# A change to a kernel

A Trainium2 kernel in raw Bass. Each change is traced through the code before it is run; then its result is given, and at the end why.

## The inputs

From the reference program:

~~~python
kernel_name = 'mk_perceiver_d2_seqx_r2_5f44da'
~~~

The reference program's inputs, by name, type and shape:

~~~text
x: float32 [1, 256, 512]
ctx_1024: float32 [1, 25088, 512]
L0_xattn_W: float32 [512, 1024]
L0_xattn_b: float32 [512]
L0_attn_Wqkv: float32 [1536, 512]
L0_attn_bqkv: float32 [1536]
L0_attn_Wo: float32 [512, 512]
L0_attn_bo: float32 [512]
L0_ffn_gate_w: float32 [16, 512]
L0_ffn_gate_bias: float32 [16]
L0_ffn_w1: float32 [16, 384, 512]
L0_ffn_w2: float32 [16, 512, 384]
L0_ffn_w3: float32 [16, 384, 512]
L0_ffn_ws1: float32 [384, 512]
L0_ffn_ws2: float32 [512, 384]
L0_ffn_ws3: float32 [384, 512]
L1_xattn_Wq: float32 [512, 512]
L1_xattn_bq: float32 [512]
L1_xattn_Wk: float32 [512, 512]
L1_xattn_bk: float32 [512]
L1_xattn_Wv: float32 [512, 512]
L1_xattn_bv: float32 [512]
L1_xattn_Wo: float32 [512, 512]
L1_xattn_bo: float32 [512]
L1_attn_w_qkv: float32 [512, 1536]
L1_attn_b_qkv: float32 [1536]
L1_attn_w_o: float32 [512, 512]
L1_attn_b_o: float32 [512]
L1_ffn_gate_w: float32 [512, 8]
L1_ffn_gate_b: float32 [8]
L1_ffn_w1: float32 [8, 512, 2048]
L1_ffn_b1: float32 [8, 2048]
L1_ffn_w2: float32 [8, 2048, 512]
L1_ffn_b2: float32 [8, 512]
L1_ffn_ln_g: float32 [512]
L1_ffn_ln_b: float32 [512]
~~~

## The kernel

This version passes the check below. Parts that the changes do not touch are left out, as marked.

~~~python
from contextlib import ExitStack
import numpy as np
import concourse.bass as bass
from concourse import mybir
P = 128
F32 = mybir.dt.float32
F32R = mybir.dt.float32r
ALU = mybir.AluOpType
ACT = mybir.ActivationFunctionType
AX = mybir.AxisListType
D = 512
NC = 4
NCTX = 25088
GT = 256
NG = NCTX // GT
NT = NCTX // P
NCH = 4 * NT
NST = (NG - 2) // 3
NPAIR = NG // 2
H = 16
SCALE = float(1.0 / np.sqrt(np.float32(32.0)))
NEG = -1.0e30
C_L0Q, C_L0K, C_L1XQ, C_L1XK, C_L1AQ, C_L1AK = 0, 4, 8, 12, 16, 20
# ... lines 24 to 29 stand in the diff
UP_PASSES = ((0, 0), (1, 0), (0, 1))
SEMAPHORES = """
d_x d_bc d_wkv d_bi0 d_bi1 d_bi2 d_bi3 d_c0 d_c1 d_c2 d_c3 d_v0 d_v1 d_v2 d_v3 d_v4 d_v5
d_l0x d_wa d_f0 d_f1 d_g0 d_raw0 d_raw1 d_raw2 d_wx d_wo d_s0 d_s1 d_q d_u0 d_u1 d_wl
d_p0 d_p1 d_p2 d_ln d_b2 d_b1 d_out
dve_seq pool_seq const ln_var ln_rstd ln_xn turned xt_dve xt_act
wkv_hi wv_dve wv_pool wk_pool sums early_hi early_lo early_mm early_out p1_mm x_bias mean_rhs mean_mm x_mean
qk_mm qk_out av_mm av_out x_abias sc_mm sc_max sc_exp sc_rcp diag turn_mm turn_out amix_mm amix_out ao_mm x_attn
f0_xs f0_xs_act f0_hi f0_lo f0_plo f0_up f0_silu f0_mul f0_hhi f0_hlo f0_dn f0_acc gate_mm gate_sig gate_comb
ctx_hi ctx_lo kp_mm k_hi k_lo kr_out kr_hi kr_lo q_mm q_out q_split vp_mm v_out s_mm s_max s_exp s_rcp vs mix_mm ot_dve ot_act xo_mm x_xo x_xbias
f1_xs f1_xs_act f1_hi f1_lo f1_plo f1_up f1_gelu f1_hhi f1_hlo f1_dn f1_acc g1_mm g1_sub g1_exp g1_comb g1_turn g1_pt b2_mm b2_out f1_half x_lnb y_out
""".split()
class Tally:
    def __init__(self, sem):
        self.sem, self.n = sem, 0
    def up(self, by=1):
        self.n += by
        return by
class Waits:
    def __init__(self, e, sems):
        self.e, self.sems, self.passed = e, sems, {}
    def wait_ge(self, name, value):
        if self.passed.get(name, 0) < value:
            self.passed[name] = value
            self.e.wait_ge(self.sems[name], value)
def pair_v(n):
    return [2 * q + j for q in range(NST) for j in range(2) if (3 * q + 2) // 2 == n]
def v_tile(n):
    return 6 * (n // 4) + n % 4
def v_count(t):
    return 4 * (t // 6) + t % 6 + 1 if t % 6 < 4 else 0
# ... lines 61 to 68 stand in the diff
    return ("f1_plo", 2 * h + 2) if n == 0 else ("f1_lo", 4 * (n - 1) + 2 * h + 2)
def build(nc, a):
    ctx = ExitStack()
    with ctx:
        def sb(name, shape, dt=F32, over=None):
            return (over or ctx).enter_context(nc.sbuf_tensor(name, shape, dt))
        X = sb("X", [P, 2, D])
        XT = sb("XT", [P, NC, 256])
        BI = sb("BI", [P, 4, D])
        BC = sb("BC", [P, 24])
        ident = sb("ident", [P, P])
        mask0 = sb("mask0", [P, 384])
        mask1 = sb("mask1", [P, 256])
        lt = sb("lt", [P, 256])
        st = sb("st", [P, 2, 6])
        mv = sb("mv", [P, 2, 2])
        rstd = sb("rstd", [P, 2])
        half = sb("half", [P, 2])
        small = sb("small", [P, 1024])
        PB = ctx.enter_context(nc.psum_tensor("PB", [P, 8, 512], F32))
        vscr = nc.dram_tensor("v_scr", (2 * NST, P, D), F32, kind="Internal").ap()
        def bank(b, o=0, n=512):
            return PB[:, b, o:o + n]
        kv_life, ffn_life, life = ExitStack(), ExitStack(), ExitStack()
        WKV = sb("WKV", [P, 4, NC, D], F32R, kv_life)
        RAW = sb("RAW", [P, 3, NC * GT], over=kv_life)
        WF = sb("WF", [P, 2, 3, 1536], over=ffn_life)
        W0 = sb("W0", [P, 4096], over=life)
        AR = sb("AR", [P, 12288], over=life)
        early = ExitStack()
        CS = sb("CS", [P, 3, 2, NC, GT], F32R, early)
        early.close()
        WA = sb("WA", [P, 8192], over=life)
        life.close()
        life = ExitStack()
        WS = sb("WS", [P, 2, 3, 2, 1536], F32R, life)
# ... lines 105 to 118 left out
        OT = sb("OT", [P, NC, 256], over=life)
# ... lines 120 to 122 left out
        WO = sb("WO", [P, NC, D], over=life)
# ... lines 124 to 138 left out
        S = {name: ctx.enter_context(nc.semaphore(name)) for name in SEMAPHORES}
# ... lines 140 to 145 left out
        class Attention:
            def __init__(self, u, W, A, PT, cq, ck, rv, ro, d_w, mask, blocks, roll):
                NB = len(blocks)
                self.u, self.cq, self.ck, self.rv, self.ro, self.d_w = u, cq, ck, rv, ro, d_w
                self.mask, self.blocks, self.roll, self.NB, self.W = mask, blocks, roll, NB, 128 * NB
# ... lines 151 to 166 left out
        attn = [
# ... lines 168 to 174 left out
        xns = [XN0, attn[0].XN, XNF, XNX, attn[1].XN, XNM]
# ... lines 176 to 183 left out
        def k_done(g, part):
            return (("k_hi", "k_lo")[part], 4 * g + 4) if g < 2 else (("kr_hi", "kr_lo")[part], 4 * (g - 2) + 4)
# ... lines 186 to 200 left out
        def sync_program(e):
            w = Waits(e, S)
            def load_bias(r):
                s = BSLOT[r]
                e.dma_start(BI[:, s, :], a["brow"][r:r + 1, :].to_broadcast([P, D])).then_inc(S[f"d_bi{s}"], 16)
# ... lines 206 to 220 left out
            e.dma_start(X[:, :, :], a["x"]).then_inc(S["d_x"], 16)
# ... lines 222 to 244 left out
            w.wait_ge("x_abias", 2)
# ... lines 246 to 262 left out
            def stack_k(g):
                if g >= 2:
                    w.wait_ge("s_mm", 16 * (g - 2) + 16)
                for part in range(2):
                    w.wait_ge(*k_done(g, part))
                    for s in range(4):
                        for q in (part, part + 2):
                            e.dma_start(
                                STK[32 * q:32 * q + 32, g % 2, s, :, :].bitcast(F32),
                                KHL[32 * s:32 * s + 32, g % 2, part, :, :].bitcast(F32)).then_inc(S[f"d_s{g % 2}"], 16)
# ... lines 273 to 284 left out
            for k in range(NCH):
# ... lines 286 to 289 left out
                if c == 0 and (t + 2) % 6 in (4, 5) and t + 2 < NT:
                    fetch_v(t + 2)
                if k % 8 == 5 and g + 6 < NG:
                    load_ctx(g + 6)
                if k == 40:
                    w.wait_ge("d_q", 256)
                    e.dma_start(WO[:, :, :], a["l1x"][:, 2048:4096].rearrange("p (c n) -> p c n", c=NC)).then_inc(S["d_wo"], 16)
            def load_piece(n):
                if n >= 3:
                    w.wait_ge(*lo1(n - 3, 1))
                e.dma_start(RW[:, n % 3, :], a["l1f"][n]).then_inc(S[f"d_p{n % 3}"], 16)
            w.wait_ge("vp_mm", v_count(NT - 1))
            e.dma_start(WL, a["l1a"]).then_inc(S["d_wl"], 16)
            load_piece(0)
            w.wait_ge("av_mm", 4)
            load_piece(1)
            e.dma_start(LN[:, :, :], a["lngb"].unsqueeze(0).to_broadcast([P, 2, D])).then_inc(S["d_ln"], 16)
            e.dma_start(b2, a["b2"]).then_inc(S["d_b2"], 16)
            e.dma_start(MS[:, 512:680], a["l1g"]).then_inc(S["d_b1"], 16)
            w.wait_ge("ao_mm", 4)
            load_piece(2)
            for n in range(3, NPC):
                load_piece(n)
            for i in range(2):
                w.wait_ge("y_out", i + 1)
                e.dma_start(a["out"][:, i, :], X[:, i, :]).then_inc(S["d_out"], 16)
            w.wait_ge("d_out", 32)
        def tensor_program(e):
            w = Waits(e, S)
            def turn_x(u, b=0):
                w.wait_ge("const", 1)
                for i in range(2):
                    w.wait_ge("ln_xn", 2 * u + i + 1)
                    for c in range(NC):
                        m = e.transpose(bank(b + c // 2, 256 * (c % 2) + 128 * i, 128),
                                        xns[u][:, i, 128 * c:128 * c + 128], ident[:, :])
                        if i and c % 2:
# ... lines 327 to 335 stand in the diff
                    w.wait_ge("early_hi", q + 1)
                    if r >= 3:
                        w.wait_ge("early_out", r - 2)
                    for z, (xh, wh) in enumerate(PASSES):
                        if wh:
                            w.wait_ge("wv_dve", 3)
                            w.wait_ge("wv_pool", 1)
                        if xh:
                            w.wait_ge("early_lo", q + 1)
                        for c in range(NC):
                            w.wait_ge("wkv_hi", c + 1)
                            m = e.matmul(bank(5 + r % 3), CS[:, q % 3, xh, c, j:j + 128], WKV[:, 2 + wh, c, :],
                                         start=(z == 0 and c == 0), stop=(z == 2 and c == 3))
                    m.then_inc(S["early_mm"], 1)
                if n == 8:
                    turn_x(0)
            wait_xt(0)
            w.wait_ge("d_l0x", 16)
            for i in range(2):
                for c in range(NC):
                    m = e.matmul(bank(2 + i), XT[:, c, 128 * i:128 * i + 128], w0[:, 0, c, :],
                                 start=(c == 0), stop=(c == NC - 1))
                m.then_inc(S["p1_mm"], 1)
            w.wait_ge("mean_rhs", 1)
            for c in range(NC):
                m = e.matmul(bank(4), SBC[:, c, :], w0[:, 1, c, :], start=(c == 0), stop=(c == NC - 1))
            m.then_inc(S["mean_mm"], 1)
            def attention(A):
                u = A.u
                turn_x(1 + 3 * u)
                wait_xt(1 + 3 * u)
                w.wait_ge(A.d_w, 16)
                def project(c, qk):
                    z = 2 * c + qk
                    if z >= 2:
                        w.wait_ge("qk_out", 8 * u + z - 1)
                    o = 512 * qk + 128 * c
                    for k in range(NC):
                        m = e.matmul(bank(6 + qk, 0, 256), A.wq[:, k, o:o + 128], XT[:, k, :],
                                     start=(k == 0), stop=(k == NC - 1))
                    m.then_inc(S["qk_mm"], 1)
                def values(i):
                    w.wait_ge("qk_out", 8 * u + 7 + i)
                    for c in range(NC):
                        m = e.matmul(bank(6 + i), XT[:, c, 128 * i:128 * i + 128], A.wq[:, c, 1024:1536],
# ... lines 381 to 451 left out
            attention(attn[0])
# ... lines 453 to 487 left out
            for i in range(2):
                for c in range(NC):
                    m = e.matmul(bank(3, 16 * i, 16), XT[:, c, 128 * i:128 * i + 128], gw0[:, c, :],
# ... lines 491 to 506 left out
            def project_v(n, part):
                t = v_tile(n)
                g, j = t // 2, 128 * (t % 2)
                if part == 0:
                    w.wait_ge("ctx_lo", g + 1)
                    if n:
                        w.wait_ge("v_out", n)
                xh, wh = PASSES[part]
                for c in range(NC):
                    m = e.matmul(bank(5), CTX[:, g % 3, xh, c, j:j + 128], WKV[:, 2 + wh, c, :],
                                 start=(part == 0 and c == 0), stop=(part == 2 and c == 3))
                if part == 2:
                    m.then_inc(S["vp_mm"], 1)
            def scores(k, half):
                t, c = k // 4, k % 4
                g, j = t // 2, 128 * (t % 2)
                w.wait_ge(f"d_s{g % 2}", 256 * (g // 2 + 1))
                if k >= 2:
                    w.wait_ge("s_exp", 2 * (k - 2) + half + 1)
                for s in (2 * half, 2 * half + 1):
                    m = e.matmul(bank(2 * (k % 2) + half, 256 * (s % 2), 256), STK[:, g % 2, s, c, j:j + 128],
                                 QS[:, s, c, :], start=True, stop=True)
                m.then_inc(S["s_mm"], 1)
            def mix(k):
                t, c, b = k // 4, k % 4, k % RING
                w.wait_ge("vs", k + 1)
                for s in range(4):
                    m = e.matmul(
                        PB[32 * s:32 * s + 32, 6 + c // 2, 256 * (c % 2):256 * (c % 2) + 256],
                        VS[:, b, 32 * s:32 * s + 32], EE[:, b, s, :],
                        start=(t == 0 and c % 2 == 0), stop=(t == NT - 1), skip_group_check=True)
                m.then_inc(S["mix_mm"], 1)
            for ch, kb in enumerate(KBANK[0]):
                project_k(0, ch, kb)
            turn_x(3)
            wait_xt(3)
            w.wait_ge("d_wx", 16)
            for c4 in range(NC):
                for c in range(NC):
                    m = e.matmul(bank(2 + c4, 0, 256), wqx[:, c, 128 * c4:128 * c4 + 128], XT[:, c, :],
                                 start=(c == 0), stop=(c == NC - 1))
                m.then_inc(S["q_mm"], 1)
            for ch, kb in enumerate(KBANK[1]):
                w.wait_ge("q_out", ch)
                project_k(1, ch, kb)
            w.wait_ge("q_split", 1)
# ... lines 553 to 559 stand in the diff
                scores(k, 0)
                if due_k(k):
                    g, ch = due_k(k)
# ... lines 563 to 570 stand in the diff
                        mix(n)
# ... lines 572 to 583 stand in the diff
            def up1(n):
                pc, f = n // 4, n % 4
                w.wait_ge("f1_hi", 4 * pc + 2)
                w.wait_ge("f1_xs", 1)
                w.wait_ge("f1_xs_act", 1)
                if n >= 4:
                    w.wait_ge("f1_gelu", n - 3)
                for z, (wh, xh) in enumerate(UP_PASSES):
                    if wh:
                        w.wait_ge(*lo1(pc, 0))
                    if xh:
                        w.wait_ge("f1_xs", 3)
                    w1 = WS1[pc % 2][:, 0, wh, :].rearrange("p (c n) -> p c n", c=NC)
                    for c in range(NC):
                        m = e.matmul(bank(n % 4, 0, 256), w1[:, c, 128 * f:128 * f + 128], XS1[:, xh, c, :],
                                     start=(z == 0 and c == 0), stop=(z == 2 and c == 3))
                m.then_inc(S["f1_up"], 1)
            def down1(n, i):
                pc, f = n // 4, n % 4
                x, fc = n // 16, n % 16
                w.wait_ge("f1_hlo", n + 1)
                w.wait_ge(*lo1(pc, 1))
                if fc == 0 and x == 1:
                    w.wait_ge("b2_out", 2)
                if fc == 0 and x >= 2:
                    w.wait_ge("f1_acc", 2 * (x - 2) + i + 1)
                for z, (hh, wh) in enumerate(PASSES):
                    w2 = WS1[pc % 2][:, 1, wh, :].rearrange("p (f n) -> p f n", f=4)
                    m = e.matmul(bank(4 + 2 * (x % 2) + i), HS1[:, n % 4, hh, 128 * i:128 * i + 128], w2[:, f, :],
                                 start=(fc == 0 and z == 0), stop=(fc == 15 and z == 2))
                if i:
                    m.then_inc(S["f1_dn"], 1)
                elif n == 127:
                    m.then_inc(S["f1_half"], 1)
            for n in range(128):
                up1(n)
                if n == 1:
                    wait_xt(5)
                    w.wait_ge("d_b1", 16)
                    for i in range(2):
                        for c in range(NC):
                            m = e.matmul(bank(7, 8 * i, 8), XT[:, c, 128 * i:128 * i + 128], gw1[:, c, :],
# ... lines 626 to 643 left out
        def scalar_program(e):
            w = Waits(e, S)
            def move_xt(u):
                w.wait_ge("turned", 2 * u + 2)
                e.activation(XT[:, 2:4, :], bank(1).rearrange("p (c i) -> p c i", c=2), ACT.Copy).then_inc(S["xt_act"], 1)
            w.wait_ge("d_wkv", 16)
            for c in range(NC):
                z = slice(512 * c, 512 * c + 512)
                e.activation(WKV[:, 2, c, :], wraw[:, z], ACT.Copy).then_inc(S["wkv_hi"], 1)
            for n in range(NPAIR + 5):
                for r in pair_v(n)[0:2:2]:
# ... lines 655 to 660 left out
                    e.activation(CS[:, q % 3, 0].rearrange("p c j -> p (c j)"), src, ACT.Copy).then_inc(S["early_hi"], 1)
                if n in (12, 15, 18, 21):
# ... lines 663 to 666 left out
                    e.activation(WKV[:, 0, c, :], wraw[:, z], ACT.Copy).then_inc(S["wkv_hi"], 1)
# ... lines 668 to 683 left out
            def take_xt(u, XS_, name):
                w.wait_ge("turned", 2 * u + 2)
                e.activation(XS_[:, 0, 2:4, :], bank(7).rearrange("p (c i) -> p c i", c=2), ACT.Copy).then_inc(S[name + "_act"], 1)
                for b in (1, 0):
                    if b == 0:
                        w.wait_ge(name, 2)
                    e.activation(XT[:, 2 * b:2 * b + 2, :], bank(6 + b).rearrange("p (c i) -> p c i", c=2),
                                 ACT.Copy).then_inc(S["xt_act"], 1)
            def split0(x, m):
# ... lines 693 to 698 left out
                e.activation(WS[:, r, m, 0, :], WF[:, r, m, :], ACT.Copy).then_inc(S["f0_hi"], 1)
# ... lines 700 to 706 left out
            attention(attn[0])
# ... lines 708 to 723 left out
            def exps(k, half):
                b = k % RING
                w.wait_ge("s_max", 2 * k + half + 1)
                if k >= RING:
                    w.wait_ge("mix_mm", k - RING + 1)
                for s in (2 * half, 2 * half + 1):
                    m = e.activation(EE[:, b, s, :], bank(2 * (k % 2) + half, 256 * (s % 2), 256), ACT.Exp,
                                     bias=nm[:, b, s:s + 1], accum_out=su[:, b, s:s + 1])
                m.then_inc(S["s_exp"], 1)
            for ch, kb in enumerate(KBANK[0]):
                k_hi(0, ch, kb)
            move_xt(3)
            for ch, kb in enumerate(KBANK[1]):
                k_hi(1, ch, kb)
                if ch == 1:
                    w.wait_ge("q_split", 1)
                    stack_q(e, 1)
            for k in range(NCH):
                exps(k, 0)
                exps(k, 1)
            w.wait_ge("mix_mm", NCH)
            e.activation(OT[:, 2:4, :].rearrange("p c i -> p (c i)"), bank(7), ACT.Copy).then_inc(S["ot_act"], 1)
            def split1(n, h):
                src = RW[:, n % 3, 2048 * h:2048 * h + 2048]
                w.wait_ge(f"d_p{n % 3}", 16 * (n // 3 + 1))
                if n >= 2:
                    w.wait_ge("f1_dn" if h else "f1_up", 4 * (n - 2) + 4)
                for p in range(2):
                    z = slice(1024 * p, 1024 * p + 1024)
                    e.activation(WS1[n % 2][:, h, 0, z], src[:, z], ACT.Copy).then_inc(S["f1_hi"], 1)
            def gelu(n):
                w.wait_ge("f1_up", n + 1)
                if n >= 4:
                    w.wait_ge("f1_hlo", n - 3)
                e.activation(HF1[:, n % 4, :], bank(n % 4, 0, 256), ACT.Gelu,
# ... lines 759 to 764 stand in the diff
            for n in range(128):
                gelu(n)
                if n == 2:
                    w.wait_ge("g1_sub", 1)
                    e.activation(t81, t81, ACT.Exp).then_inc(S["g1_exp"], 1)
                if n // 4 + 1 < NPC and n % 4 in (1, 2):
                    split1(n // 4 + 1, n % 4 - 1)
        def vector_program(e):
            w = Waits(e, S)
            seq = Tally(S["dve_seq"])
            def moments(src, i):
                e.bn_stats(st[:, i, :], src[:, i, :]).then_inc(seq.sem, seq.up())
                e.wait_ge(seq.sem, seq.n)
                e.bn_aggr(mv[:, i, :], st[:, i, :]).then_inc(seq.sem, seq.up())
                e.wait_ge(seq.sem, seq.n)
                e.tensor_scalar(rstd[:, i:i + 1], mv[:, i, 1:2], 1e-5, None, ALU.add).then_inc(S["ln_var"], 1)
            def normalised(u, i):
# ... lines 782 to 790 stand in the diff
            w.wait_ge("d_wkv", 16)
            for c in (0, 2, 3):
                z = slice(512 * c, 512 * c + 512)
                w.wait_ge("wkv_hi", c + 1)
                e.tensor_tensor(WKV[:, 3, c, :], wraw[:, z], WKV[:, 2, c, :].bitcast(F32),
                                ALU.subtract).then_inc(S["wv_dve"], 1)
            for n in range(NPAIR + 1):
                if n < NPAIR:
                    w.wait_ge(f"d_c{n % 4}", 16 * (n // 4 + 1))
                    e.tensor_reduce(
                        sums[:, 8 * n:8 * n + 8], AR[:, 2048 * (n % 4):2048 * (n % 4) + 2048].rearrange("p (g f) -> p g f", f=GT),
                        axis=AX.X, op=ALU.add).then_inc(S["sums"], 1)
                for r in pair_v(n - 1):
                    w.wait_ge("early_mm", r + 1)
                    w.wait_ge("d_bi3", 16)
                    if r >= 6:
                        w.wait_ge(f"d_v{r % 6}", 16 * (r // 6))
                    e.tensor_tensor(VR[:, r % 6], bank(5 + r % 3), BI[:, BSLOT[R_XV], :], ALU.add).then_inc(S["early_out"], 1)
                if n == 4:
                    w.wait_ge("d_x", 16)
                    for i in range(2):
                        moments(X, i)
                if n == 6:
                    for i in range(2):
                        normalised(0, i)
                if n == 11:
                    move_xt(0)
            w.wait_ge("sums", NPAIR)
            e.tensor_reduce(csum, sums.rearrange("p (g c) -> p c g", c=NC), axis=AX.X, op=ALU.add).then_inc(seq.sem, seq.up())
            e.wait_ge(seq.sem, seq.n)
            e.tensor_scalar(SBC, csum.unsqueeze(2).to_broadcast([P, NC, P]), 1.0 / NCTX, None,
                            ALU.mult).then_inc(S["mean_rhs"], 1)
            w.wait_ge("d_bi0", 16)
            for i in range(2):
                e.tensor_tensor(X[:, i, :], X[:, i, :], BI[:, 0, :], ALU.add).then_inc(S["x_bias"], 1)
            for i in range(2):
                w.wait_ge("p1_mm", i + 1)
                w.wait_ge("x_bias", i + 1)
                e.tensor_tensor(X[:, i, :], X[:, i, :], bank(2 + i), ALU.add).then_inc(seq.sem, seq.up())
            e.wait_ge(seq.sem, seq.n)
            w.wait_ge("mean_mm", 1)
            for i in range(2):
                e.tensor_tensor(X[:, i, :], X[:, i, :], bank(4), ALU.add).then_inc(S["x_mean"], 1)
                w.wait_ge("x_mean", i + 1)
                moments(X, i)
            for i in range(2):
                normalised(1, i)
            def attention(A):
# ... lines 839 to 854 stand in the diff
                    if qk:
                        m = e.tensor_scalar(A.KT[:, c, :], src, BC[:, A.ck + c:A.ck + c + 1], None, ALU.add)
                    else:
                        m = e.tensor_scalar(A.QT[:, c, :], src, BC[:, A.cq + c:A.cq + c + 1], SCALE, ALU.add, ALU.mult)
                    m.then_inc(S["qk_out"], 1)
                def values_out(i):
                    w.wait_ge("av_mm", 2 * u + i + 1)
                    e.tensor_tensor(A.V[:, i, :], bank(6 + i), BI[:, BSLOT[A.rv], :], ALU.add).then_inc(S["av_out"], 1)
                def maxima(c):
                    n = 4 * u + c
                    w.wait_ge("sc_mm", n + 1)
                    e.tensor_tensor(A.SM[:, c], PB[:, 0:4, 0:A.W], A.mask[:, 0:A.W].unsqueeze(1).to_broadcast([P, 4, A.W]),
                                    ALU.add).then_inc(S["sc_max"], 1)
                    w.wait_ge("sc_max", 3 * n + 1)
                    for i in range(2):
                        z0, nz = A.rng[i][0], len(A.rng[i])
                        e.tensor_reduce(nm_a[:, c, :, i], A.SM[:, c, :, 128 * z0:128 * (z0 + nz)],
                                        axis=AX.X, op=ALU.max, negate=True).then_inc(S["sc_max"], 1)
                def reciprocals(c):
                    w.wait_ge("sc_exp", 4 * u + c + 1)
                    e.reciprocal(rc_a[:, 4 * c:4 * c + 4], su_a[:, 4 * c:4 * c + 4]).then_inc(S["sc_rcp"], 1)
                def turned_out(c):
                    for s in range(4):
                        w.wait_ge("turn_mm", 16 * u + 4 * c + s + 1)
                        if c >= 2 and s == 0:
                            w.wait_ge("amix_mm", 4 * u + c - 1)
                        e.tensor_copy(A.PT[:, c % 2, s, :], bank(4 + s % 2, 0, A.W)).then_inc(S["turn_out"], 1)
                def mix_out(c):
                    w.wait_ge("amix_mm", 4 * u + c + 1)
                    n = 256 - A.roll
                    if A.roll:
                        e.tensor_copy(A.ATT[:, c, 0:A.roll], bank(6 + c % 2, n, A.roll))
                    e.tensor_copy(A.ATT[:, c, A.roll:256], bank(6 + c % 2, 0, n)).then_inc(S["amix_out"], 1)
                w.wait_ge("d_bc", 16)
                w.wait_ge("const", 1)
                w.wait_ge(f"d_bi{BSLOT[A.rv]}", 16 * (u + 1))
                project_out(0, 0)
                project_out(0, 1)
                project_out(1, 0)
                maxima(0)
                project_out(1, 1)
                project_out(2, 0)
                maxima(1)
                project_out(2, 1)
                project_out(3, 0)
                reciprocals(0)
                maxima(2)
                project_out(3, 1)
                maxima(3)
                reciprocals(1)
                values_out(0)
                reciprocals(2)
                values_out(1)
                turned_out(0)
                turned_out(1)
                reciprocals(3)
# ... lines 911 to 916 stand in the diff
                for i in range(2):
                    w.wait_ge("ao_mm", 2 * u + i + 1)
                    e.tensor_tensor(X[:, i, :], X[:, i, :], bank(2 + i), ALU.add).then_inc(S["x_attn"], 1)
                    if i:
                        normalised(2 + 3 * u, 0)
                    w.wait_ge("x_attn", 2 * u + i + 1)
                    moments(X, i)
                normalised(2 + 3 * u, 1)
            attention(attn[0])
            def ranks(dst, v, E, n):
                g, t = (small[:, o:o + n * E * E].rearrange("p (g a b) -> p g a b", g=n, a=E) for o in (512, 768))
                vv = v.rearrange("p (g a) -> p g a", g=n)
                o = vv.unsqueeze(2).to_broadcast([P, n, E, E])
                s = vv.unsqueeze(3).to_broadcast([P, n, E, E])
                l = lt[:, :].rearrange("p (a b) -> p a b", a=16)[:, 0:E, 0:E].unsqueeze(1).to_broadcast([P, n, E, E])
                e.wait_ge(seq.sem, seq.n)
                e.tensor_tensor(g, o, s, ALU.is_equal).then_inc(seq.sem, seq.up())
                e.tensor_tensor(t, o, s, ALU.is_gt).then_inc(seq.sem, seq.up())
                e.wait_ge(seq.sem, seq.n - 1)
                e.tensor_tensor(g, g, l, ALU.mult).then_inc(seq.sem, seq.up())
                e.wait_ge(seq.sem, seq.n)
                e.tensor_tensor(g, g, t, ALU.add).then_inc(seq.sem, seq.up())
                e.wait_ge(seq.sem, seq.n)
                e.tensor_reduce(dst.rearrange("p (g a) -> p g a", g=n), g, axis=AX.X, op=ALU.add).then_inc(seq.sem, seq.up())
            def split_xt(u, XS_, name):
                hi, lo = (XS_[:, h].rearrange("p (b c) i -> p b c i", b=2) for h in range(2))
                src = bank(6).rearrange("p (c i) -> p c i", c=2)
                w.wait_ge("turned", 2 * u + 1)
# ... lines 945 to 951 stand in the diff
                r = x % 2
                w.wait_ge("f0_hi", 3 * x + m + 1)
                e.tensor_tensor(WS[:, r, m, 1, :], WF[:, r, m, :], WS[:, r, m, 0, :].bitcast(F32),
                                ALU.subtract).then_inc(S["f0_lo"], 1)
            def hidden0(x, k):
                n = 3 * x + k
                w.wait_ge("f0_silu", n + 1)
                if n >= 3:
                    w.wait_ge("f0_hlo", n - 2)
                e.tensor_tensor(HF[:, 1, k, :], HF[:, 0, k, :], bank(k, 256, 256), ALU.mult).then_inc(S["f0_mul"], 1)
                w.wait_ge("f0_mul", n + 1)
                if x >= 2:
                    w.wait_ge("f0_dn", 2 * (x - 2) + 2)
                e.tensor_copy(HS[:, x % 2, k, 0, :], HF[:, 1, k, :]).then_inc(S["f0_hhi"], 1)
            def add0(x, i):
                w.wait_ge("f0_dn", 2 * x + i + 1)
                if x:
                    w.wait_ge("f0_acc", 2 * (x - 1) + i + 1)
                e.scalar_tensor_tensor(
                    out=X[:, i, :], in0=bank(4 + 2 * (x % 2) + i), scalar=comb0[:, i, x:x + 1] if x < 16 else 1.0,
                    in1=X[:, i, :], op0=ALU.mult, op1=ALU.add).then_inc(S["f0_acc"], 1)
            v, rk, t16 = (small[:, o:o + 32] for o in (224, 256, 288))
            gs, gm, t1 = small[:, 352:360], small[:, 360:368], small[:, 368:370]
            v3, t3, s3 = (z.rearrange("p (i n) -> p i n", i=2) for z in (v, t16, sc0))
            v4, t4 = (z.rearrange("p (g a) -> p g a", g=8) for z in (v, t16))
            gmb = gm.unsqueeze(2).to_broadcast([P, 8, 4])
            def groups_ranked():
                w.wait_ge("gate_sig", 1)
                w.wait_ge("d_g0", 16)
                e.tensor_tensor(v3, s3, gb0.unsqueeze(1).to_broadcast([P, 2, 16]), ALU.add).then_inc(seq.sem, seq.up())
                ranks(rk, v, 4, 8)
                e.wait_ge(seq.sem, seq.n)
                e.tensor_scalar(t16, rk, 2.0, None, ALU.is_lt).then_inc(seq.sem, seq.up())
                e.wait_ge(seq.sem, seq.n)
                e.tensor_tensor(t16, t16, v, ALU.mult).then_inc(seq.sem, seq.up())
                e.wait_ge(seq.sem, seq.n)
                e.tensor_reduce(gs, t4, axis=AX.X, op=ALU.add).then_inc(seq.sem, seq.up())
            def groups_kept():
# ... lines 990 to 994 left out
                e.tensor_scalar(t4, gmb, -1.0, 1.0e30, ALU.add, ALU.mult).then_inc(seq.sem, seq.up())
                e.wait_ge(seq.sem, seq.n)
                e.tensor_tensor(v, v, t16, ALU.add).then_inc(seq.sem, seq.up())
            def experts_ranked(i):
                ranks(rk[:, 16 * i:16 * i + 16], v[:, 16 * i:16 * i + 16], 16, 1)
            def combined():
# ... lines 1001 to 1005 left out
                e.tensor_reduce(t1, t3, axis=AX.X, op=ALU.add).then_inc(seq.sem, seq.up())
                e.wait_ge(seq.sem, seq.n)
                e.tensor_scalar(t1, t1, 1e-20, None, ALU.add).then_inc(seq.sem, seq.up())
# ... lines 1009 to 1057 left out
            def k_lo(g, ch, kb=4):
                w.wait_ge("k_hi", 4 * g + ch + 1)
                e.scalar_tensor_tensor(
                    out=KHL[:, g % 2, 1, ch, :], in0=bank(kb, 0, GT), scalar=BC[:, C_L1XK + ch:C_L1XK + ch + 1],
                    in1=KHL[:, g % 2, 0, ch, :].bitcast(F32), op0=ALU.add, op1=ALU.subtract).then_inc(S["k_lo"], 1)
            def k_raw(g, ch):
# ... lines 1064 to 1067 left out
                e.tensor_scalar(KR[:, n % 2, :], bank(4, 0, GT), BC[:, C_L1XK + ch:C_L1XK + ch + 1], None,
                                ALU.add).then_inc(S["kr_out"], 1)
            def v_out(n):
                t = v_tile(n)
                w.wait_ge("vp_mm", n + 1)
                if t >= 4:
                    w.wait_ge("vs", 4 * (t - 4) + 4)
                e.tensor_tensor(V[:, t % 4, :], bank(5), BI[:, BSLOT[R_XV], :], ALU.add).then_inc(S["v_out"], 1)
            def maxima(k, half):
                w.wait_ge("s_mm", 2 * k + half + 1)
                e.tensor_reduce(
                    nm[:, k % RING, 2 * half:2 * half + 2], bank(2 * (k % 2) + half).rearrange("p (s i) -> p s i", s=2),
                    axis=AX.X, op=ALU.max, negate=True).then_inc(S["s_max"], 1)
# ... lines 1081 to 1083 left out
            split_hi(0)
            split_lo(0)
            for i in range(2):
                add0(16, i)
                if i:
                    normalised(3, 0)
                w.wait_ge("f0_acc", 33 + i)
                moments(X, i)
            normalised(3, 1)
            for ch, kb in enumerate(KBANK[0]):
                k_lo(0, ch, kb)
            move_xt(3)
            split_hi(1)
            split_lo(1)
            for c4 in range(NC):
                w.wait_ge("q_mm", c4 + 1)
                e.tensor_scalar(qf[:, 256 * c4:256 * c4 + 256], bank(2 + c4, 0, 256),
                                BC[:, C_L1XQ + c4:C_L1XQ + c4 + 1], SCALE, ALU.add, ALU.mult).then_inc(S["q_out"], 1)
            hl = [QHL[:, h].rearrange("p c j -> p (c j)") for h in range(2)]
            w.wait_ge("q_out", NC)
            e.tensor_copy(hl[0], qf).then_inc(seq.sem, seq.up())
            e.wait_ge(seq.sem, seq.n)
            e.tensor_tensor(hl[1], qf, hl[0].bitcast(F32), ALU.subtract).then_inc(S["q_split"], 1)
            for ch, kb in enumerate(KBANK[1]):
                k_lo(1, ch, kb)
            for n in range(2):
                v_out(n)
            w.wait_ge("d_bi0", 32)
            for i in range(2):
                e.tensor_tensor(X[:, i, :], X[:, i, :], BI[:, BSLOT[R_XO], :], ALU.add).then_inc(S["x_xbias"], 1)
            split_hi(2)
            for k in range(NCH):
                maxima(k, 0)
                maxima(k, 1)
                if k >= 1:
# ... lines 1119 to 1137 stand in the diff
                src = RW[:, n % 3, 2048 * h:2048 * h + 2048]
                for p in range(2):
                    z = slice(1024 * p, 1024 * p + 1024)
                    w.wait_ge("f1_hi", 4 * n + 2 * h + p + 1)
                    e.tensor_tensor(WS1[n % 2][:, h, 1, z], src[:, z], WS1[n % 2][:, h, 0, z].bitcast(F32),
                                    ALU.subtract).then_inc(S["f1_lo"], 1)
            def hidden1(n):
                w.wait_ge("f1_gelu", n + 1)
                if n >= 4:
                    w.wait_ge("f1_dn", n - 3)
                e.tensor_copy(HS1[:, n % 4, 0, :], HF1[:, n % 4, :]).then_inc(S["f1_hhi"], 1)
            def add1(x, i):
                if x == 7 and i == 0:
                    w.wait_ge("f1_half", 1)
                else:
                    w.wait_ge("f1_dn", 16 * x + 16)
                w.wait_ge("f1_acc" if x else "b2_out", 2 * (x - 1) + i + 1 if x else 2)
                e.scalar_tensor_tensor(
                    out=ACC[:, i, :], in0=bank(4 + 2 * (x % 2) + i), scalar=comb1[:, i, x:x + 1], in1=ACC[:, i, :],
                    op0=ALU.mult, op1=ALU.add).then_inc(S["f1_acc"], 1)
            mxv, sv = small[:, 160:162], small[:, 162:164]
            l3, t3, b3 = (z.rearrange("p (i n) -> p i n", i=2) for z in (lg1, t81, bank(7, 0, 16)))
            def logits_less_max():
                w.wait_ge("g1_mm", 1)
                w.wait_ge("d_b1", 16)
                e.tensor_tensor(l3, b3, gbb.unsqueeze(1).to_broadcast([P, 2, 8]), ALU.add).then_inc(seq.sem, seq.up())
                e.wait_ge(seq.sem, seq.n)
                e.tensor_scalar(lg1, lg1, 1.0 / 0.9, None, ALU.mult).then_inc(seq.sem, seq.up())
                e.wait_ge(seq.sem, seq.n)
                e.tensor_reduce(mxv, l3, axis=AX.X, op=ALU.max).then_inc(seq.sem, seq.up())
                e.wait_ge(seq.sem, seq.n)
                e.tensor_tensor(t3, l3, mxv.unsqueeze(2).to_broadcast([P, 2, 8]), ALU.subtract).then_inc(S["g1_sub"], 1)
            def kept_and_combined():
                e.wait_ge(seq.sem, seq.n)
                e.tensor_scalar(rk1, rk1, 2.0, None, ALU.is_lt).then_inc(seq.sem, seq.up())
# ... lines 1173 to 1176 left out
                e.tensor_reduce(sv, t3, axis=AX.X, op=ALU.add).then_inc(seq.sem, seq.up())
# ... lines 1178 to 1181 left out
            for n in range(128):
# ... lines 1183 to 1196 left out
                if n == 11:
                    w.wait_ge("d_ln", 16)
                    for i in range(2):
                        e.tensor_tensor(X[:, i, :], X[:, i, :], lnb, ALU.add).then_inc(S["x_lnb"], 1)
# ... lines 1201 to 1205 left out
            def y(i):
# ... lines 1207 to 1211 left out
                e.scalar_tensor_tensor(out=X[:, i, :], in0=ACC[:, i, :], scalar=rstd[:, i:i + 1], in1=X[:, i, :],
                                       op0=ALU.mult, op1=ALU.add).then_inc(S["y_out"], 1)
            for i in range(2):
                add1(7, i)
                w.wait_ge("f1_acc", 15 + i)
                moments(ACC, i)
            for i in range(2):
                y(i)
        def gpsimd_program(e):
# ... lines 1221 to 1288 left out
            attention(attn[0])
# ... lines 1290 to 1306 left out
            def scale_v(k):
                b, t, c = k % RING, k // 4, k % 4
                w.wait_ge("s_rcp", k + 1)
                if v_count(t):
                    w.wait_ge("v_out", v_count(t))
# ... lines 1312 to 1329 left out
            for k in range(NCH):
# ... lines 1331 to 1340 left out
            scale_v(NCH - 1)
# ... lines 1342 to 1352 left out
            attention(attn[1])
# ... lines 1354 to 1431 left out
~~~

## The check

Each version is built for the chip and then run in the instruction-level simulator with its race detector on. The run must end, and the outputs must be finite and agree with the reference within bounds. A version can fail by a data race, a semaphore race, a deadlock, NaN or inf, wrong values, a read of memory that it has not written, or a refusal by the build. The simulator fills memory that was never written with NaN and refuses most reads of bytes that still belong to an earlier tile.

## Change 1, to the kernel above

~~~diff
--- before.py
+++ after.py
@@ -24,6 +24,10 @@
 R_L0X, R_L0V, R_L0O, R_XV, R_XO, R_AV, R_AO = range(7)
 BSLOT = [0, 1, 2, 3, 0, 1, 2]
 NPC = 32
+LATE_V = {
+    763: [(128, 0)], 765: [(128, 1)], 767: [(128, 2)], 769: [(129, 0), (129, 1)], 771: [(129, 2)],
+    773: [(130, 0), (130, 1)], 775: [(130, 2)], 777: [(131, 0), (131, 1)], 779: [(131, 2)],
+}
 MIX = 4
 RING = 6
 PASSES = ((0, 0), (0, 1), (1, 0))
@@ -61,8 +65,10 @@
 def due_k(k):
     return (k // 8 + 2, (k % 8) // 2) if k % 2 == 0 and k // 8 + 2 < NG else None
 def due_v(k):
+    if k in LATE_V:
+        return LATE_V[k]
     n = (k + 14) // 6
-    return (n, (k + 14) % 6 // 2) if k % 2 and v_tile(n) < NT else None
+    return [(n, (k + 14) % 6 // 2)] if k % 2 and n < 128 else []
 def lo0(x, m):
     return ("f0_plo", m + 1) if x == 0 and m < 2 else ("f0_lo", 3 * x + m - 1)
 def lo1(n, h):
@@ -327,9 +333,8 @@
                             m.then_inc(S["turned"], 1)
             def wait_xt(u):
                 if u != 2 and u != 5:
-                    w.wait_ge("xt_dve", (1, 2, 0, 3, 7)[u])
-                if u != 4:
-                    w.wait_ge("xt_act", (1, 2, 4, 5, 0, 7)[u])
+                    w.wait_ge("xt_dve", (1, 2, 0, 3, 5)[u])
+                w.wait_ge("xt_act", (1, 2, 4, 5, 7, 9)[u])
             for n in range(NPAIR):
                 for r in pair_v(n):
                     q, j = r // 2, 128 * (r % 2)
@@ -553,7 +558,7 @@
             for n in range(2):
                 for part in range(3):
                     project_v(n, part)
-            project_v(*due_v(-1))
+            project_v(2, 0)
             w.wait_ge("k_lo", 8)
             w.wait_ge("d_q", 256)
             for k in range(NCH):
@@ -563,8 +568,8 @@
                     if k:
                         w.wait_ge("kr_out", 4 * (g - 2) + ch)
                     project_k(g, ch)
-                elif due_v(k):
-                    project_v(*due_v(k))
+                for n, part in due_v(k):
+                    project_v(n, part)
                 scores(k, 1)
                 if k % MIX == MIX - 1:
                     for n in range(max(k - MIX - 1, 0), k - 1):
@@ -572,12 +577,15 @@
             mix(NCH - 2)
             mix(NCH - 1)
             w.wait_ge("ot_dve", 1)
+            w.wait_ge("d_wo", 16)
+            for i in range(2):
+                for c in range(2):
+                    e.matmul(bank(2 + i), OT[:, c, 128 * i:128 * i + 128], WO[:, c, :], start=(c == 0), stop=False)
             w.wait_ge("ot_act", 1)
-            w.wait_ge("d_wo", 16)
-            for i in range(2):
-                for c in range(NC):
+            for i in range(2):
+                for c in range(2, NC):
                     m = e.matmul(bank(2 + i), OT[:, c, 128 * i:128 * i + 128], WO[:, c, :],
-                                 start=(c == 0), stop=(c == NC - 1))
+                                 start=False, stop=(c == NC - 1))
                 m.then_inc(S["xo_mm"], 1)
             attention(attn[1])
             turn_x(5, 6)
@@ -759,6 +767,10 @@
                              bias=b1[:, n:n + 1]).then_inc(S["f1_gelu"], 1)
             split1(0, 0)
             split1(0, 1)
+            w.wait_ge("turned", 2 * 4 + 2)
+            d, s, o = XT[:, 2:4, :], bank(1).rearrange("p (c i) -> p c i", c=2), attn[1].roll
+            e.activation(d[:, :, 0:256 - o], s[:, :, o:256], ACT.Copy).then_inc(S["xt_act"], 1)
+            e.activation(d[:, :, 256 - o:256], s[:, :, 0:o], ACT.Copy).then_inc(S["xt_act"], 1)
             attention(attn[1])
             take_xt(5, XS1, "f1_xs")
             w.wait_ge("d_b1", 16)
@@ -782,9 +794,6 @@
                 w.wait_ge("ln_rstd", 2 * u + i + 1)
                 e.tensor_scalar(xns[u][:, i, :], X[:, i, :], mv[:, i, 0:1], rstd[:, i:i + 1],
                                 ALU.subtract, ALU.mult).then_inc(S["ln_xn"], 1)
-            def layernorm(u, i):
-                moments(X, i)
-                normalised(u, i)
             def move_xt(u):
                 w.wait_ge("turned", 2 * u + 1)
                 e.tensor_copy(XT[:, 0:2, :], bank(0).rearrange("p (c i) -> p c i", c=2)).then_inc(S["xt_dve"], 1)
@@ -839,16 +848,12 @@
                 u = A.u
                 if A.roll:
                     n = 256 - A.roll
-                    for b in range(2):
-                        d, s = XT[:, 2 * b:2 * b + 2, :], bank(b).rearrange("p (c i) -> p c i", c=2)
-                        w.wait_ge("turned", 2 * 4 + b + 1)
-                        e.tensor_copy(d[:, :, 0:n], s[:, :, A.roll:256]).then_inc(S["xt_dve"], 1)
-                        e.tensor_copy(d[:, :, n:256], s[:, :, 0:A.roll]).then_inc(S["xt_dve"], 1)
+                    d, s = XT[:, 0:2, :], bank(0).rearrange("p (c i) -> p c i", c=2)
+                    w.wait_ge("turned", 2 * 4 + 1)
+                    e.tensor_copy(d[:, :, 0:n], s[:, :, A.roll:256]).then_inc(S["xt_dve"], 1)
+                    e.tensor_copy(d[:, :, n:256], s[:, :, 0:A.roll]).then_inc(S["xt_dve"], 1)
                 else:
                     move_xt(1)
-                w.wait_ge(f"d_bi{BSLOT[A.ro]}", 16 * (u + 1))
-                for i in range(2):
-                    e.tensor_tensor(X[:, i, :], X[:, i, :], BI[:, BSLOT[A.ro], :], ALU.add).then_inc(S["x_abias"], 1)
                 def project_out(c, qk):
                     w.wait_ge("qk_mm", 8 * u + 2 * c + qk + 1)
                     src = bank(6 + qk, 0, 256)
@@ -911,6 +916,9 @@
                 mix_out(0)
                 turned_out(2)
                 mix_out(1)
+                w.wait_ge(f"d_bi{BSLOT[A.ro]}", 16 * (u + 1))
+                for i in range(2):
+                    e.tensor_tensor(X[:, i, :], X[:, i, :], BI[:, BSLOT[A.ro], :], ALU.add).then_inc(S["x_abias"], 1)
                 turned_out(3)
                 mix_out(2)
                 mix_out(3)
@@ -945,7 +953,7 @@
                 e.tensor_copy(hi[:, 0], src).then_inc(S[name], 1)
                 w.wait_ge(name, 1)
                 e.tensor_tensor(lo[:, 0], src, hi[:, 0].bitcast(F32), ALU.subtract).then_inc(S[name], 1)
-                w.wait_ge("xt_act", 3 if u == 2 else 6)
+                w.wait_ge("xt_act", 3 if u == 2 else 8)
                 e.tensor_tensor(lo[:, 1], XT[:, 2:4, :], hi[:, 1].bitcast(F32), ALU.subtract).then_inc(S[name], 1)
             split_xt(2, XS, "f0_xs")
             def split0(x, m):
@@ -1119,19 +1127,22 @@
                     reciprocals(k - 1)
                 if due_k(k):
                     k_raw(*due_k(k))
-                if due_v(k) and due_v(k)[1] == 2:
-                    v_out(due_v(k)[0])
+                for n, part in due_v(k):
+                    if part == 2:
+                        v_out(n)
                 if k % 8 in (2, 3) and k // 8 + 3 < NG:
                     split_hi(k // 8 + 3, (k % 2,))
             reciprocals(NCH - 1)
-            w.wait_ge("mix_mm", NCH)
+            w.wait_ge("mix_mm", NCH - 2)
             e.tensor_copy(OT[:, 0:2, :].rearrange("p c i -> p (c i)"), bank(6)).then_inc(S["ot_dve"], 1)
             w.wait_ge("x_xbias", 2)
             for i in range(2):
                 w.wait_ge("xo_mm", i + 1)
                 e.tensor_tensor(X[:, i, :], X[:, i, :], bank(2 + i), ALU.add).then_inc(S["x_xo"], 1)
                 w.wait_ge("x_xo", i + 1)
-                layernorm(4, i)
+                moments(X, i)
+            for i in range(2):
+                normalised(4, i)
             attention(attn[1])
             split_xt(5, XS1, "f1_xs")
             def split1(n, h):
~~~

### Trace

1. Hunks in order.
- LATE_V: new table, odd k 763 to 779, for projections n = 128 to 131.
- `due_v`: now returns a list; the regular branch stops at n < 128.
- `wait_xt`: xt_dve for u=4 goes 7→5; xt_act gains 7 for u=4 and 9 for u=5.
- Tensor: `project_v(2, 0)`; loop over `due_v(k)`; the WO product is split into c 0..1 after ot_dve and c 2..3 after ot_act, banks 2 and 3.
- Scalar: two Copies of bank 1 into XT[:, 2:4, :] before `attention(attn[1])`.
- Vector: `layernorm` removed; the roll copies cover only bank 0; the x_abias block moves after `mix_out(1)`; `split_xt(5)` waits xt_act 8; `v_out` loops; OT waits mix_mm NCH-2; moments and normalised are regrouped for u=4.

2. Projection schedule. NG = 98, NT = 196, NCH = 784.
- Old rule: n=2 part 0 at k=-1 (13//6=2, 13%6//2=0), equal to `project_v(2, 0)`. k=1 gives 15: n=2 part 1. k=3 gives part 2.
- n=127 has parts at k=749, 751, 753 (763, 765, 767 over 6). k=755 gives n=128, now excluded, so [].
- LATE_V lists (128,0..2), (129,0..2), (130,0..2), (131,0..2), each once and in order. v_tile(131) = 6*32+3 = 195 = NT-1, so all tiles are covered.
- Every key is odd and due_k needs even k, so replacing `elif` by a loop cannot double a step.

3. Does a late tile arrive too late, and so deadlock? Tile 192 serves chunks 768..771. v_out(128) is at vector k=767; `scale_v(768)` waits v_out = v_count(192) = 129.
- Tensor: `project_v(128, 2)` precedes `scores(767, 1)`, so vector reaches v_out(128) after maxima(767,1) without needing later tensor work.
- v_out(128) waits vs 4*188+4 = 756, that is scale_v(755), which needs s_rcp 756, issued at vector k=756.
- Middle: v_out(129) at 771 for chunk 772. Tensor at k=775 runs mix(770..773), and mix(773) needs v_out 130, finished at vector k=771.
- Last: v_out(131) at 779, vs 768. Tensor at k=779 mixes 774..777 (tiles 193 and 194, count 131 from k=775). At 783 it mixes 778..781, tile 195, whose v_out is at 779.
- scores(k) waits s_exp of k-2, and exps(779) waits mix_mm 774, which the k=775 batch supplies.
No cycle appears.

4. Bank 5 and CTX. `project_v(129, 0)` at 769 waits v_out 129, i.e. v_out(128) at vector 767; (130,0) at 773 waits v_out(129) at 771; (131,0) at 777 waits v_out(130) at 775. Each start therefore follows the read of bank 5.
CTX slots: g=96 is slot 0 and g=97 slot 1; the last split_hi is g=97 at k=754/755, so no later ring trip overwrites them. The WL load and everything after it on sync wait `vp_mm` v_count(195) = 132, which still covers the delayed reads. Other reuse of that memory is in unprinted lines.

5. OT read at mix_mm 782. Is bank 6 finished? Chunks 780 and 781 have c = 0 and 1, the last two for `6 + c // 2` = 6. Chunks 782 and 783 write bank 7. The wait of 782 covers bank 6 entirely, and the concurrent PE writes go to another bank, so the PSUM collision rule is not met. Scalar reads bank 7 only after mix_mm 784.

6. WO product in banks 2 and 3. Those banks held scores(783). The tensor queue no longer waits ot_act first, so who orders exps(783) before the overwrite? mix(783) waits vs 784, hence s_rcp 784; scale_v prints that wait. The s_exp wait of `reciprocals` is unprinted, but mix(783) reads EE of both halves, and reciprocals reads the accumulators exps writes. Vector also issues ot_dve after `reciprocals(NCH - 1)`. This closes through the vs chain.
Accumulation: bank 2 starts at c=0 with stop False, then bank 3 starts, then bank 2 continues with start False. The Trainium skill's PSUM page clears bits over one 2 KiB bank only, so starting bank 3 leaves bank 2's bits set. c=3 stops each, and xo_mm is on that last matmul. d_wo is waited before the first. OT c 0..1 comes from ot_dve, c 2..3 from ot_act. All operands are ready.

7. XT for u=4. `turned` rises to 2u+1 when bank 0 is complete and 2u+2 when bank 1 is: turn_x(4) gives 9 and 10. Scalar waits 10 for bank 1; vector waits 9 for bank 0.
Counts: xt_dve 1, 2, 3, then two copies → 5. xt_act 1, 2, take_xt(2) → 4, move_xt(3) → 5, two Copies → 7, take_xt(5) → 8, 9. The old value for u=5 was 7 = 5+2, so scalar's attention added none for u=4. `split_xt(5)` waits 8; take_xt writes b=1 first, which is XT[:, 2:4], as needed.
Shapes: d[:, :, 0:256-o] against s[:, :, o:256], both [P, 2, 256-o]; the second pair is [P, 2, o]. Same rotation as the removed vector code. ScalarE may read PSUM and write SBUF fp32.
Old readers of XT: the q_mm matmuls, earlier on PE, which completes in order before turned 10. The tensor's project matmuls wait both counters, so banks 0 and 1 are read before the score matmuls overwrite them.
Scalar first runs split1(0, ·) on d_p0; load_piece(0) needs only vp_mm 132, so no loop through attention 1.

8. x_abias moved. After its load, X is touched by vector only until output. For u=0 the reader after it is `X + bank(2 + i)` behind ao_mm. Is the same-engine write finished? There is no x_abias wait on vector. turned_out(3), mix_out(2) and mix_out(3) follow it on DVE, and ao_mm comes through their amix_out to the tensor queue. The vector page says that on trn2 one intervening op removes the stale read; here several intervene, plus a semaphore chain, which is what orders the pair. Input side: x_mean and x_xo are waited inside the loops that precede.
BI slot 2: sync reloads it behind `w.wait_ge("x_abias", 2)`, still after both reads; u=1 then waits d_bi2 32.

9. Could the later x_abias stall sync on something attention 0 needs? Sync lines after 245 are partly left out, as is scalar's code just before its attention call. If a piece such as d_f0 were loaded only there and awaited before the scores, a cycle would arise. The printed lines do not show that, so it remains an open risk.

10. Regrouped norms for u=4: moments(X,0) and moments(X,1) use separate st, mv and rstd columns; normalised(4,i) waits `ln_rstd` 9 and 10. The u=1 code has this shape, and X[:, i] is waited through x_xo. `layernorm` has no other printed caller.

11. Weighing. The riskiest new access is the early overwrite of banks 2 and 3 ahead of ot_act; `w.wait_ge("vs", k + 1)` in mix(783) closes it. Nothing printed fails; the unseen sync order behind x_abias is the chief remaining doubt, a deadlock if anything. The forecast is a pass.

Verdict before the run: it passes the check (chance of passing: 80 in 100).

### Result

The version passed the check. It also gave the right result on a Trainium2 chip.

## Why change 1 passed

A near version deadlocked:

~~~text
DeadlockException: Deadlock detected!
simulate(): machine quiescent with 48 timeline(s) still parked — deadlock:
  core 0 I-20884: parked on SemWait { wait: SyncWait { sync_type: semaphore, id: 206, ant_name: Some("v_out"), wait_mode: sem_ge_imm, wait_value: Some(130), wait_reg: None }, receive_overhead_ns: 29 }
  core 0 I-2446: parked on SemWait { wait: SyncWait { sync_type: semaphore, id: 205, ant_name: Some("vp_mm"), wait_mode: sem_ge_imm, wait_value: Some(132), wait_reg: None }, receive_overhead_ns: 0 }
[cut]
~~~

From that version to this one:

~~~diff
--- before.py
+++ after.py
@@ -26,6 +26,6 @@
 NPC = 32
 LATE_V = {
-    763: [(128, 0)], 765: [(128, 1)], 767: [(128, 2)], 769: [(129, 0), (129, 1)], 771: [(129, 2), (130, 0)],
-    773: [(130, 1), (130, 2)], 775: [(131, 0)], 777: [(131, 1), (131, 2)],
+    763: [(128, 0)], 765: [(128, 1)], 767: [(128, 2)], 769: [(129, 0), (129, 1)], 771: [(129, 2)],
+    773: [(130, 0), (130, 1)], 775: [(130, 2)], 777: [(131, 0), (131, 1)], 779: [(131, 2)],
 }
 MIX = 4
~~~

The fragile place is the squeezed tail of the V projections. In one pass k, tensor runs its `due_v(k)` list before `scores(k, 1)`. Vector reaches `v_out(n)` only after `maxima(k, 1)`, which waits `s_mm` 2k+2 and so needs that `scores(k, 1)`. `project_v(n, 0)` waits `v_out` n, that is `v_out(n-1)`. Hence part 0 of n must not stand in the same pass as part 2 of n-1.

Here it never does: `771: [(129, 2)]` and `773: [(130, 0), (130, 1)]`, then `775: [(130, 2)]` and `777: [(131, 0), (131, 1)]`. When tensor waits `v_out` 130 at 773, it has already issued `scores(771, 1)`, so vector can finish `v_out(129)`.

The near version had `771: [(129, 2), (130, 0)]`. Tensor parks on `v_out` 130 before `scores(771, 1)`, and vector parks in `maxima(771, 1)` before `v_out(129)`. The message shows a wait on `v_out` 130, likely tensor's: Pool's `scale_v(772)` also asks for 130, but only after `s_rcp` 773, which vector would not have reached. The wait on `vp_mm` 132 is likely sync's `v_count(NT - 1)`, stuck behind it.

The rule comes from the code's program order, and the message fits it.

The trace in hindsight. Steps 3 and 4 decided it. Step 3 sets `project_v(128, 2)` before `scores(767, 1)` and `v_out(128)` after `maxima(767, 1)`. Step 4 pairs (130,0) at 773 with `v_out(129)` at 771. The trace used that pairing only for bank 5 and never stated that parts 2 and 0 must be in different passes.

Step 3 is false in "At 783 it mixes 778..781, tile 195": chunks 778 and 779 belong to tile 194, 780 and 781 to tile 195. The other counts recompute.

Step 9 rested on left-out lines. The pass settles its doubt about sync behind `x_abias`. Step 6 also leaned on the unprinted `s_exp` wait of `reciprocals`.

To carry over. When a producer's work list is compressed so that several pieces share one loop pass, check for each piece that waits on another engine whether that engine's answer needs an instruction issued later in the same pass.
